# A change to a kernel

A Trainium2 kernel in raw Bass. Each change is traced through the code before it is run; then its result is given, and at the end why.

## The inputs

From the reference program:

~~~python
kernel_name = 'mk_vit_tower_d1_tok_img768_r4_afa6cb'
~~~

The reference program's inputs, by name, type and shape:

~~~text
x: float32 [8, 3, 128, 128]
L0_tok_ln_gamma: float32 [3840]
L0_tok_ln_beta: float32 [3840]
L0_tok_w: float32 [3840, 192]
L0_tok_b: float32 [192]
L0_attn_qkv_w: float32 [576, 192]
L0_attn_qkv_b: float32 [576]
L0_attn_out_w: float32 [192, 192]
L0_attn_out_b: float32 [192]
L0_ffn_router_w: float32 [8, 192]
L0_ffn_w1: float32 [8, 192, 768]
L0_ffn_b1: float32 [8, 768]
L0_ffn_w2: float32 [8, 768, 192]
L0_ffn_b2: float32 [8, 192]
~~~

## The kernel

This version passes the check below. Parts that the changes do not touch are left out, as marked.

~~~python
from contextlib import ExitStack
import concourse.bass as bass
from concourse import mybir
F32 = mybir.dt.float32
F32R = mybir.dt.float32r
U32 = mybir.dt.uint32
ALU = mybir.AluOpType
ACT = mybir.ActivationFunctionType
AX_X = mybir.AxisListType.X
P = 128
PATCH = 16
LN_EPS = 1e-5
HEADS = 12
STRIDE = 8
NEG = -1e30
def vit_tower(nc, x, tok_gamma, tok_beta, tok_w, tok_b, qkv_w, qkv_b, out_w, out_b,
              router_w, w1, b1, w2, b2, out):
    B, C, IMG, _ = x.shape
    D = tok_w.shape[1]
    E, _, F = w1.shape
    GRID = IMG // PATCH
    S = GRID * GRID
    T = B * S
    TT = T // P
    HD = D // HEADS
    NK = S // STRIDE
    SHIFTS = 5
    FEAT = SHIFTS * C * PATCH * PATCH
    QR = PATCH // 2
    REM = D - P
    FC = F // P
    SPAN = 3 * D + D + E
    OUT0, ROUT0 = 3 * D, 4 * D
    WROWS = 96
    HALO = 112
    NX = 8
    LMH = 2 * D + 2
    HIGH0 = D + 2
    STAGE = 2 * F + FC * D
    assert (D, HD, S, T, E, F) == (192, 16, 64, 512, 8, 768)
    with ExitStack() as ctx:
        def sb(name, shape, dt=F32):
            return ctx.enter_context(nc.sbuf_tensor(name, shape, dt))
        def sem(name):
            return ctx.enter_context(nc.semaphore(name))
        ps = ctx.enter_context(nc.psum_tensor("ps", [P, 8, 512], F32))
        BAND0 = 160
        band = sb("band", [P, 432])
        from_right = sb("from_right", [P, P])
        from_left = sb("from_left", [P, P])
        ident = band[:, BAND0:BAND0 + P]
        ones_f = sb("ones_f", [P, P])
        ones_r = sb("ones_r", [P, P], F32R)
        neg_half = sb("neg_half", [P, 4])
        euler = sb("euler", [P, TT, E])
        group = sb("group", [P, 16])
        group8 = sb("group8", [P, 8])
        tri = sb("tri", [P, NK, 8])
        tri_p = sb("tri_p", [P, NK, 8])
        near = sb("near", [P, 2, 16])
        mask = sb("mask", [P, NK + 2])
        head_of_row = sb("head_of_row", [P, 8])
        head_of_key = sb("head_of_key", [P, HEADS])
        key_rep = sb("key_rep", [S, B, NK, HEADS])
        v_s = sb("v_s", [S, D])
        iota_e = sb("iota_e", [P, E])
        early = sb("early", [P, C * QR * IMG + 2 * GRID * HALO])
        img = early[:, 0:C * QR * IMG].rearrange("p (c q w) -> p c q w", c=C, q=QR)
        halo_g = early[:, C * QR * IMG:].rearrange("p (k w r) -> p k w r", k=2, w=GRID)
        gb_nat = sb("gb_nat", [P, 2, 3, SHIFTS * C])
        gb = sb("gb", [P, 2, SHIFTS, 3 * C])
        gb_halo = sb("gb_halo", [P, 2, 2])
        shifted = sb("shifted", [P, SHIFTS * 2 * C * D])
        wsh = shifted[:, :].rearrange("p (s h n) -> p s h n", s=SHIFTS, h=2)
        merge = sb("merge", [P, (2 * C + 4) * D])
        w_sum = merge[:, 0:2 * C * D].rearrange("p (h c n) -> p h c n", h=2, c=C)
        w_halo = merge[:, 2 * C * D:(2 * C + 2) * D].rearrange("p (k n) -> p k n", k=2)
        wm_halo = merge[:, (2 * C + 2) * D:].rearrange("p (k n) -> p k n", k=2)
        big_r = sb("big_r", [P, 2 * NX * T], F32R)
# ... lines 80 to 85 left out
        W1H, W1L, W1R, W2S = 0, F, 2 * F, 3 * F
        wsplit = [sb(f"wsplit{i}", [P, 3 * F + FC * 2 * D], F32R) for i in range(2)]
        wlmh = wsplit[1][:, 0:NX * LMH].rearrange("p (k n) -> p k n", k=NX)
        stage0 = sb("stage0", [P, STAGE])
        staged = [stage0[:, :], early[:, 0:STAGE]]
# ... lines 91 to 125 left out
        G, TG = 2, 2 * P
        kb = early[:, STAGE:STAGE + 8 * D].rearrange("p (t s n) -> p t s n", t=TT, s=2)
        qb = raw[:, 4 * D:8 * D].rearrange("p (t n) -> p t n", t=TT)
        prod = halo[:, 0:4 * D].rearrange("p (r s n) -> p r s n", r=2, s=2)
        part_sum = [a.rearrange("p (r t n) -> p r t n", r=2, t=2) for a in (halo[:, 4 * D:8 * D], raw[:, 8 * D:12 * D])]
        ptsb = halo[0:WROWS, 3 * T:4 * T]
        qt = sq[:, 0, :, :]
        kts = sq[:, 1, 0, 0:2 * S].rearrange("p (k n) -> p k n", k=2)
        kbd_a = sq[:, 1, 1, :].rearrange("p (b g j) -> p b g j", b=B, g=8)
        kbd_b = sq[:, 2, 0, 0:B * 4 * NK].rearrange("p (b g j) -> p b g j", b=B, g=4)
        NS = NK + 2
        sc = sb("sc", [P, TT, NS, HEADS])
        pr = sb("pr", [P, TT, NS, HEADS])
        mx = sb("mx", [P, TT, HEADS])
        den = sb("den", [P, TT, HEADS])
        rden = sb("rden", [P, TT, HEADS])
        ao = merge[:, 0:TT * 2 * P].rearrange("p (t n) -> p t n", t=TT)
        aot = big_r[:, 0:4 * T].rearrange("p (k t) -> p k t", k=4)
        h2 = merge[:, TT * 2 * P:TT * (2 * P + D)].rearrange("p (t n) -> p t n", t=TT)
        acc = h2
        n2t = big_r[:, 4 * T:8 * T].rearrange("p (k t) -> p k t", k=4)
        g_hi = big_r[:, 8 * T:12 * T].rearrange("p (k t) -> p k t", k=4)
        g_lo = big_r[:, 12 * T:16 * T].rearrange("p (k t) -> p k t", k=4)
        NG = 4
        gf = early[:, STAGE:STAGE + NG * T].rearrange("p (k t) -> p k t", k=NG)
        lg = sb("lg", [P, TT, E])
        ex = sb("ex", [P, TT, E])
        top = sb("top", [P, TT, 8])
        topi = sb("topi", [P, TT, 8], U32)
        topf = sb("topf", [P, TT, 8])
        oh = sb("oh", [P, 2, TT, E])
        gs = sb("gs", [P, 2, TT])
        gates = sb("gates", [P, TT, E])
        gt = halo[0:E, 0:T].rearrange("e (t p) -> e t p", t=TT)
        lgt = halo[0:E, T:2 * T]
        d_img, d_gb, d_halo_w = sem("d_img"), sem("d_gb"), sem("d_halo_w")
        d_wsh = [[sem(f"d_wsh{half}_{s}") for s in range(SHIFTS)] for half in range(2)]
        d_bqk, c_edge, c_pick, s_wdup = sem("d_bqk"), sem("c_edge"), sem("c_pick"), sem("s_wdup")
        d_rows, d_small = sem("d_rows"), sem("d_small")
        d_stage = [sem("d_stage0"), sem("d_stage1")]
        d_out = sem("d_out")
        c_halo0, c_gath0, c_pool, c_band, c_shiftm, c_ones, c_mask = (
            sem(n) for n in ("c_halo0", "c_gath0", "c_pool", "c_band", "c_shiftm", "c_ones", "c_mask"))
        s_gbps, s_gb, s_m, s_gather = sem("s_gbps"), sem("s_gb"), sem("s_m"), sem("s_gather")
        s_xt, s_xhi, s_xlo, s_xsq, s_sqsum = (sem(n) for n in ("s_xt", "s_xhi", "s_xlo", "s_xsq", "s_sqsum"))
        s_ht, s_hcopy, s_hedge, s_hhi, s_hlo, s_hsq = (
            sem(n) for n in ("s_ht", "s_hcopy", "s_hedge", "s_hhi", "s_hlo", "s_hsq"))
        s_merge, s_whi, s_wlo = sem("s_merge"), sem("s_whi"), sem("s_wlo")
        s_watps, s_wathi, s_watlo = sem("s_watps"), sem("s_wathi"), sem("s_watlo")
        s_beta, s_emb, s_sumsq = sem("s_beta"), sem("s_emb"), sem("s_sumsq")
        s_stat, s_pow, s_u, s_urow = sem("s_stat"), sem("s_pow"), sem("s_u"), sem("s_urow")
        s_t1, s_t2, s_h = sem("s_t1"), sem("s_t2"), sem("s_h")
        s_bn, s_mv, s_ve, s_rs, s_n = (sem(n) for n in ("s_bn", "s_mv", "s_ve", "s_rs", "s_n"))
        s_hb, s_vssb = sem("s_hb"), sem("s_vssb")
        s_tile = [sem(f"s_tile{c}") for c in range(C)]
        s_nt, s_nhi, s_nlo = sem("s_nt"), sem("s_nhi"), sem("s_nlo")
# ... lines 182 to 190 left out
        s_n2t, s_n2hi, s_n2lo = sem("s_n2t"), sem("s_n2hi"), sem("s_n2lo")
        s_rt, s_gmax, s_gsub, s_gexp, s_gtop, s_gidx, s_goh, s_gden, s_gate = (
            sem(n) for n in ("s_rt", "s_gmax", "s_gsub", "s_gexp", "s_gtop", "s_gidx", "s_goh", "s_gden", "s_gate"))
        s_gtps, s_gt, s_b2, s_acc0 = sem("s_gtps"), sem("s_gt"), sem("s_b2"), sem("s_acc0")
        s_mm1, s_gelu, s_ghi, s_glo, s_mm2 = (sem(n) for n in ("s_mm1", "s_gelu", "s_ghi", "s_glo", "s_mm2"))
        s_w1hi, s_w2hi, s_w1lo, s_w2lo = (sem(n) for n in ("s_w1hi", "s_w2hi", "s_w1lo", "s_w2lo"))
        s_acc = sem("s_acc")
# ... lines 198 to 206 left out
        XB = [1, 2, 3, 4, 5, 6]
        HB = [1, 2, 3, 4]
        WB = [5, 6, 5, 6]
# ... lines 210 to 212 left out
        NTB, QB, KB, VB, SB = (5, 6), 7, 6, (6, 0, 1, 2), 7
        PTB, PVB, ATB, OB, N2B = (6, 2), (0, 1), (3, 4), (5, 6), (7, 4)
        RB = 5
        LAG = 3
        HPB = [0, 1, 2, 3]
        GTB = HPB[(2 * FC - LAG - 1) % 4]
        AB = [4, 5, 6, 7]
        WGROUPS = [(0, 0, 4, 0), (1, 0, 4, 0), (0, 4, 4, 384), (1, 4, 4, 384)]
        XGROUPS = 2 * C
        def gather_halo(eng, k):
            px = img.rearrange("p c q (w x) -> p w c q x", x=PATCH)
            g = nc.vector
            q_edge = QR - 1 if k == 0 else 0
            g.tensor_copy(halo_g[:, k, 1:GRID, 0:3 * QR].rearrange("p w (c q) -> p w c q", c=C),
                          px[:, 0:GRID - 1, :, :, PATCH - 1]).then_inc(s_gather, 1)
            g.tensor_copy(halo_g[:, k, 0:GRID - 1, 3 * QR:6 * QR].rearrange("p w (c q) -> p w c q", c=C),
                          px[:, 1:GRID, :, :, 0]).then_inc(s_gather, 1)
            g.tensor_copy(halo_g[:, k, :, 64:HALO].rearrange("p w (c x) -> p w c x", c=C),
                          px[:, :, :, q_edge, :]).then_inc(s_gather, 1)
        GATHERS = 3
        def retile(copy_op, c):
            copy_op(tiles[c], img[:, c].rearrange("p q (w x) -> p w q x", x=PATCH)).then_inc(s_tile[c], 1)
        def by_near_p(engine, g, s):
            ts = slice(2 * g, 2 * g + 2)
            return engine.tensor_tensor(part_sum[g][:, s].rearrange("p t (g d) -> p t g d", d=HD),
                                        kv[:, ts, s, D:].rearrange("p t (g d) -> p t g d", d=HD),
                                        pr[:, ts, NK + s].unsqueeze(3).broadcast_to([P, 2, HEADS, HD]), ALU.mult)
        def split_low(pool, e, slot):
            st, ws = staged[slot], wsplit[slot]
            pool.wait_ge(s_w1hi, e * 2 + 1)
            nc.gpsimd.tensor_tensor(ws[:, W1L:W1L + F], st[:, 0:F], ws[:, W1H:W1H + F].bitcast(F32),
                                    ALU.subtract).then_inc(s_w1m, 1)
            pool.wait_ge(s_w1m, e + 1)
            pool.wait_ge(s_w1hi, e * 2 + 2)
            nc.gpsimd.tensor_tensor(ws[REM:P, W1R:W1R + F], st[REM:P, F:2 * F],
                                    ws[REM:P, W1R:W1R + F].bitcast(F32), ALU.subtract).then_inc(s_w1lo, 1)
            pool.wait_ge(s_w1lo, e + 1)
            pool.wait_ge(s_w2hi, e * 2 + 2)
            w2v = ws[:, W2S:].rearrange("p (c n) -> p c n", c=FC)
            nc.gpsimd.tensor_tensor(w2v[:, :, 0:D], st[:, 2 * F:].rearrange("p (c n) -> p c n", c=FC),
                                    w2v[:, :, D:].bitcast(F32), ALU.subtract).then_inc(s_w2lo, 1)
        def copy(o, a):
            return nc.scalar.activation(o, a, ACT.Copy)
        def split_high(slot, part):
            st, ws = staged[slot], wsplit[slot]
            if part < 2:
                to = (W1H, W1R)[part]
                copy(ws[:, to:to + F], st[:, part * F:(part + 1) * F]).then_inc(s_w1hi, 1)
            else:
                c = slice((part - 2) * FC // 2, (part - 1) * FC // 2)
                copy(ws[:, W2S:].rearrange("p (c n) -> p c n", c=FC)[:, c, D:],
                     st[:, 2 * F:].rearrange("p (c n) -> p c n", c=FC)[:, c]).then_inc(s_w2hi, 1)
        def small_dmas(sp):
            def every(ap):
                return ap.unsqueeze(0).broadcast_to([P, ap.shape[0]])
# ... lines 268 to 278 left out
        SMALL_DMAS, BQK_DMAS = 4, 5
        def triple(dst, x_of, w_of, x_stationary):
            order = ((0, 0), (0, 1), (1, 0), (2, 2), (3, 2)) if x_stationary else \
                ((0, 0), (1, 0), (0, 1), (2, 2), (3, 2))
            for n, (a, b) in enumerate(order):
                lhs, rhs = (x_of(a), w_of(b)) if x_stationary else (w_of(b), x_of(a))
                mm = nc.tensor.matmul(dst, lhs, rhs, start=(n == 0), stop=(n == 4))
            return mm
        HALO_W_DMAS = 3 * C
        def load_expert(sp, e, slot):
            st = staged[slot]
            w1e, w2e = w1[bass.ds(e, 1)], w2[bass.ds(e, 1)]
            sp.dma_start(st[:, 0:F], w1e[:, 0:P, :].rearrange("o p f -> (o p) f")).then_inc(d_stage[slot], 16)
            for half in range(2):
                sp.dma_start(st[half * REM:half * REM + REM, F:2 * F],
                             w1e[:, P:D, :].rearrange("o p f -> (o p) f")).then_inc(d_stage[slot], 16)
            sp.dma_start(st[:, 2 * F:].rearrange("p (c n) -> p c n", c=FC),
                         w2e.rearrange("o (c p) n -> (o p) c n", p=P)).then_inc(d_stage[slot], 16)
        STAGE_DMAS = 4
        @block.sync
        def _(sp):
# ... lines 300 to 303 left out
            OFF = [0, 1, -1, PATCH, -PATCH]
# ... lines 305 to 336 left out
        def _(pool):
            nc.gpsimd.memset(gb_nat[:, :, 2, :], 1.0).then_inc(c_ones, 1)
            step = [0]
            def then(ins):
                step[0] += 1
                ins.then_inc(c_pool, 1)
                pool.wait_ge(c_pool, step[0])
# ... lines 344 to 362 left out
            nc.gpsimd.memset(ones_f[:], 1.0).then_inc(c_ones, 1)
            nc.gpsimd.memset(euler[:], 2.718281828459045).then_inc(c_euler, 1)
            nc.gpsimd.memset(neg_half[:], -0.5).then_inc(c_ones, 1)
            nc.gpsimd.memset(nt[:, :, 0:NT0].bitcast(F32), 0.0).then_inc(c_ones, 1)
# ... lines 367 to 390 left out
            then(nc.gpsimd.tensor_tensor(tri_p[:], tri[:],
                                         group8[:, :].unsqueeze(1).broadcast_to([P, NK, 8]), ALU.mult))
            then(nc.gpsimd.memset(near[:], 0.0))
            then(nc.gpsimd.affine_select(out=near[:], in_=near[:], compare_op=ALU.not_equal, fill=NEG,
# ... lines 395 to 410 left out
            def rstd(which, g):
                pool.wait_ge(s_ve, which * G + g + 1)
                nc.gpsimd.tensor_tensor(rs[:, which, 2 * g:2 * g + 2], ve[:, which, 2 * g:2 * g + 2],
                                        neg_half[:, 0:2], ALU.pow).then_inc(s_rs, 1)
            pool.wait_ge(c_ones, 4)
            for g in range(G):
                ts = slice(2 * g, 2 * g + 2)
                pool.wait_ge(s_stat, g + 1)
                nc.gpsimd.tensor_tensor(st4[:, 5, ts], st4[:, 4, ts], neg_half[:, ts], ALU.pow).then_inc(s_pow, 1)
                if g == 0:
                    rstd(0, 0)
            rstd(0, 1)
            pool.wait_ge(d_rows, 16 * 3)
            for t in range(TT):
                pool.wait_ge(s_kvsb, 3 * t + 3)
                nc.gpsimd.tensor_tensor(kb[:, t], kv[:, t, :, 0:D],
                                        qkvb_row[:, D:2 * D].unsqueeze(1).broadcast_to([P, 2, D]),
                                        ALU.add).then_inc(s_kb, 1)
                if t == TT - 1:
                    pool.wait_ge(s_exp, 1)
                    by_near_p(nc.gpsimd, 0, 1).then_inc(s_nvp, 1)
            pool.wait_ge(s_h, TT)
            pool.wait_ge(s_watps, 4)
            nc.gpsimd.tensor_tensor(hb[:], h[:], outb_row[:, :].unsqueeze(1).broadcast_to([P, TT, D]),
                                    ALU.add).then_inc(s_hb, 1)
            pool.wait_ge(s_exp, 2)
            by_near_p(nc.gpsimd, 1, 1).then_inc(s_nvp, 1)
            rstd(1, 0)
            rstd(1, 1)
            pool.wait_ge(c_euler, 1)
            pool.wait_ge(s_gsub, 1)
            nc.gpsimd.tensor_tensor(ex[:], euler[:], lg[:], ALU.pow).then_inc(s_gexp, 1)
            split_low(pool, 1, 1)
            with pool.Fori(1, E // 2) as i:
                for slot in range(2):
                    split_low(pool, i * 2 + slot, slot)
        @block.scalar
        def _(act):
            gv = tok_gamma.rearrange("(h p k) -> p h k", h=2, k=SHIFTS * C)
            bv = tok_beta.rearrange("(h p k) -> p h k", h=2, k=SHIFTS * C)
            act.dma_start(gb_nat[:, :, 0, :], gv).then_inc(d_gb, 16)
            act.dma_start(gb_nat[:, :, 1, :], bv).then_inc(d_gb, 16)
            act.wait_ge(d_img, 16 * B)
            retile(copy, 1)
            for g in range(XGROUPS):
                c, wh = g // 2, g % 2
                act.wait_ge(s_xt, g + 1)
                src = ps[:, XB[g], :].rearrange("p (w r k) -> p k r w", w=4, k=2)
                for out_t, s_done in ((xh, s_xhi), (sq, s_xsq))[c == C - 1:]:
                    if out_t is xh:
                        dst = xh[:, c:2 * C:C, :]
                    else:
                        dst = sq[:, c]
                    dst = dst.rearrange("p k (r w) -> p k r w", w=GRID)[:, :, :, 4 * wh:4 * wh + 4]
                    nc.scalar.activation(dst, src, ACT.Copy if out_t is xh else ACT.Square).then_inc(s_done, 1)
            for k in range(2):
# ... lines 467 to 499 left out
            def high_parts(g, ps_ready, banks, dst, done):
                act.wait_ge(ps_ready, g + 1)
                copy(dst[:, 0:4:2, g * TG:(g + 1) * TG],
                     ps[:, banks[g], :].rearrange("p (k t) -> p k t", k=2)).then_inc(done, 1)
            def transposed_q(g):
                cols = slice(g * TG, (g + 1) * TG)
                act.wait_ge(s_qt, g + 1)
                nc.scalar.activation(qt[:, 0, cols], ps[:, QB, 0:TG], ACT.Identity, bias=bqk[:, 0:1]).then_inc(s_qtsb, 1)
                nc.scalar.activation(qt[0:REM, 1, cols], ps[0:REM, QB, TG:2 * TG], ACT.Identity,
                                     bias=bqk[0:REM, 1:2]).then_inc(s_qtsb, 1)
            def token_major(t):
                b0 = 3 * (t % 2)
                act.wait_ge(s_tok, t + 1)
                copy(kv[:, t, 0], ps[:, b0, 0:2 * D]).then_inc(s_kvsb, 1)
                copy(kv[:, t, 1], ps[:, b0 + 1, 0:2 * D]).then_inc(s_kvsb, 1)
                copy(qtok[:, t], ps[:, b0 + 2, 0:D]).then_inc(s_kvsb, 1)
            def exponentials(g):
                act.wait_ge(s_sub, g + 1)
                nc.scalar.activation(pr[:, 2 * g:2 * g + 2], sc[:, 2 * g:2 * g + 2], ACT.Exp,
                                     scale=float(HD) ** -0.5).then_inc(s_exp, 1)
            def transposed_p(g):
                act.wait_ge(s_ptps, g + 1)
                copy(ptsb[:, g * TG:(g + 1) * TG], ps[0:WROWS, PTB[g], 0:TG]).then_inc(s_pt, 1)
# ... lines 523 to 542 left out
            for g in range(G):
                high_parts(g, s_n2t, N2B, n2t, s_n2hi)
            act.wait_ge(s_rl, 2)
            copy(lgt[:], ps[0:E, RB, :]).then_inc(s_rlsb, 1)
            def pair(i, last):
                for j in range(2 * FC):
                    k, f, slot = i * (2 * FC) + j, j % FC, j // FC
                    act.wait_ge(s_mm1, k + 1)
                    nc.scalar.activation(gf[:, j % NG], ps[:, HPB[j % 4], :], ACT.Gelu,
                                         bias=b1t[:, bass.ds(k, 1)]).then_inc(s_gelu, 1)
# ... lines 553 to 564 left out
        def _(pe):
# ... lines 566 to 569 left out
            def shift(n):
                return band[:, BAND0 + n:BAND0 + n + P]
# ... lines 572 to 615 left out
            def rows(ch):
                return slice(0, P if ch < 2 * C else HALO)
            def embed(ch, t):
                tok = slice(t * P, (t + 1) * P)
                nc.tensor.matmul(ps[:, EMB0 + t, 0:LMH], xh[rows(ch), ch, tok], wlmh[rows(ch), ch, :],
                                 start=(ch == 0), stop=False)
                return nc.tensor.matmul(ps[:, EMB0 + t, D:LMH], xl[rows(ch), ch, tok], wlmh[rows(ch), ch, D:],
                                        start=False, stop=(ch == NX - 1))
            def weight_sums(ch):
                return nc.tensor.matmul(ps[:, UB, 0:LMH], ones_r[rows(ch), :], wlmh[rows(ch), ch, :],
                                        start=(ch == 0), stop=(ch == NX - 1))
# ... lines 627 to 689 left out
            def transposes(g, src, ready, count, banks, done):
                for n in range(2):
                    t = 2 * g + n
                    pe.wait_ge(ready, count(t))
                    for r in range(2):
                        mm = nc.tensor.transpose(ps[:, banks[g], r * TG + n * P:r * TG + (n + 1) * P],
                                                 src[:, t, r * P:(r + 1) * P], ident)
                mm.then_inc(done, 1)
            pe.wait_ge(s_watlo, 4)
            pe.wait_ge(s_wathi, 5)
            def nx(cols):
                return lambda a: nt[:, a, cols]
            def wx_(cols):
                return lambda b: wat[:, b, cols]
            def transposed_q(g):
                cols = slice(NT0 + g * TG, NT0 + (g + 1) * TG)
                triple(ps[:, QB, 0:TG], nx(cols), wx_(slice(0, P)), False)
                triple(ps[:, QB, TG:2 * TG], nx(cols), wx_(slice(P, 2 * P)), False).then_inc(s_qt, 1)
            def token_major(t):
                b0 = 3 * (t % 2)
                if t >= 2:
                    pe.wait_ge(s_kvsb, 3 * (t - 1))
                own = slice(NT0 + t * P, NT0 + (t + 1) * P)
                before = slice(NT0 + t * P - 1, NT0 + (t + 1) * P - 1)
                triple(ps[:, b0, 0:2 * D], nx(own), wx_(slice(D, 3 * D)), True)
                triple(ps[:, b0 + 1, 0:2 * D], nx(before), wx_(slice(D, 3 * D)), True)
                triple(ps[:, b0 + 2, 0:D], nx(own), wx_(slice(0, D)), True).then_inc(s_tok, 1)
            transposes(0, n1, s_n, lambda t: 2 * t + 2, NTB, s_nt)
            pe.wait_ge(s_stat, 1)
            pe.wait_ge(s_urow, 2)
# ... lines 720 to 722 left out
            pe.wait_ge(s_h, TT)
            transposes(1, n1, s_n, lambda t: 2 * t + 2, NTB, s_nt)
            token_major(0)
            token_major(1)
# ... lines 727 to 730 left out
            strided = slice(NT0, NT0 + T, STRIDE)
            triple(ps[:, KB, 0:S], nx(strided), wx_(slice(D, D + P)), False)
            triple(ps[:, KB, S:2 * S], nx(strided), wx_(slice(D + P, D + 2 * P)), False)
            triple(ps[0:S, KB, 2 * S:2 * S + D], nx(strided), wx_(slice(2 * D, 3 * D)), True).then_inc(s_kst, 1)
            token_major(2)
            pe.wait_ge(s_qtsb, 4)
# ... lines 737 to 769 left out
            for g in range(G):
                transposes(g, ao, s_ao, lambda t: t // 2 + 1, ATB, s_at)
                pe.wait_ge(s_ahi, g + 1)
                pe.wait_ge(s_alo, g + 1)
                for n in range(2):
                    tok = slice((2 * g + n) * P, (2 * g + n + 1) * P)
                    mm = triple(ps[:, OB[g], n * D:(n + 1) * D], lambda a: aot[:, a, tok],
                                wx_(slice(OUT0, OUT0 + D)), True)
                mm.then_inc(s_op, 1)
            offs = (W1H, W1L, W1R)
            def layer1(i, j):
                ws = wsplit[j // FC]
                c0 = (j % FC) * P
                if j % FC == 0:
                    pe.wait_ge(s_w1m, i * 2 + j // FC + 1)
                    pe.wait_ge(s_w1lo, i * 2 + j // FC + 1)
                triple(ps[:, HPB[j % 4], :], lambda a: n2t[:, a, :],
                       lambda b: ws[:, offs[b] + c0:offs[b] + c0 + P], False).then_inc(s_mm1, 1)
            def layer2(i, j):
                f, slot = j % FC, j // FC
                w2c = wsplit[slot][:, W2S + f * 2 * D:W2S + (f + 1) * 2 * D]
                if f == 0:
                    pe.wait_ge(s_w2lo, i * 2 + slot + 1)
                pe.wait_ge(s_glo, i * (2 * FC) + j + 1)
                for t in range(TT):
                    tok = slice(t * P, (t + 1) * P)
                    if f == 0:
                        pe.wait_ge(s_acc, (i * 2 + slot) * TT + t + 1)
                    nc.tensor.matmul(ps[:, AB[t], 0:2 * D], g_hi[:, j % NG, tok], w2c,
                                     start=(f == 0), stop=False)
                    nc.tensor.matmul(ps[:, AB[t], D:2 * D], g_lo[:, j % NG, tok], w2c[:, D:],
                                     start=False, stop=(f == FC - 1)).then_inc(s_mm2, 1)
            pe.wait_ge(s_w1m, 1)
            pe.wait_ge(s_w1lo, 1)
            for g in range(G):
                transposes(g, n2, s_n, lambda t: 2 * TT + 2 * t + 2, N2B, s_n2t)
                cols = slice(g * TG, (g + 1) * TG)
                pe.wait_ge(s_n2hi, g + 1)
                pe.wait_ge(s_n2lo, g + 1)
                triple(ps[0:E, RB, cols], lambda a: n2t[:, a, cols], wx_(slice(ROUT0, ROUT0 + E)), False)\
                    .then_inc(s_rl, 1)
                for j in range(LAG):
                    mm = triple(ps[:, HPB[j], cols], lambda a: n2t[:, a, cols],
                                lambda b: wsplit[0][:, offs[b] + j * P:offs[b] + (j + 1) * P], False)
                    if g == 1:
                        mm.then_inc(s_mm1, 1)
            pe.wait_ge(s_rlsb, 1)
            for t in range(TT):
                mm = nc.tensor.transpose(ps[:, 7, t * E:(t + 1) * E], lgt[:, t * P:(t + 1) * P], ident[0:E, 0:E])
            mm.then_inc(s_rt, 1)
            def gated_biases():
                for t in range(TT):
                    nc.tensor.matmul(ps[:, HPB[t // 2], (t % 2) * D:(t % 2 + 1) * D], gt[:, t], b2sb[:],
                                     start=True, stop=True).then_inc(s_b2, 1)
            def steps(i, last):
                for j in range(2 * FC):
                    if j % FC == FC - 1:
                        layer2(i, j)
                    if j + LAG < 2 * FC:
                        layer1(i, j + LAG)
                    elif not last:
                        layer1(i + 1, j + LAG - 2 * FC)
                    if j % FC < FC - 1:
                        layer2(i, j)
                    if last and j == 2 * FC - LAG - 1:
                        pe.wait_ge(s_gate, 1)
                        for t in range(TT):
                            mm = nc.tensor.transpose(ps[0:E, HPB[j % 4], t * P:(t + 1) * P], gates[:, t], ident)
                        mm.then_inc(s_gtps, 1)
                    if last and j == 2 * FC - LAG:
                        pe.wait_ge(s_gt, 1)
                        gated_biases()
            with pe.Fori(0, E // 2 - 1) as i:
                steps(i, False)
            steps(E // 2 - 1, True)
        @block.vector
        def _(dve):
            def tt(o, a, b, op):
                return nc.vector.tensor_tensor(o, a, b, op)
# ... lines 849 to 859 left out
            dve.wait_ge(s_gb, 2)
            nc.vector.tensor_reduce(mcol[:], gb[:, :, :, 6:8].rearrange("p h s k -> p h k s"), AX_X,
                                    ALU.add).then_inc(s_m, 1)
            dve.wait_ge(s_m, 1)
            nc.vector.tensor_copy(wlmh[:, 0:2 * C, D:D + 2].rearrange("p (h c) k -> p h c k", h=2),
                                  mcol[:, :, :].unsqueeze(2).broadcast_to([P, 2, C, 2])).then_inc(s_m, 1)
            dve.wait_ge(c_ones, 4)
            nc.vector.tensor_copy(wlmh[0:HALO, 2 * C:NX, D:D + 2],
# ... lines 868 to 875 left out
            for g in range(XGROUPS):
# ... lines 877 to 879 left out
                def part(tensor):
                    return tensor[:, c:2 * C:C, :].rearrange("p k (r w) -> p k r w", w=GRID)[
                        :, :, :, 4 * wh:4 * wh + 4]
# ... lines 883 to 885 left out
                dve.wait_ge(s_xhi, g + 1)
                tt(part(xl), src, part(xh).bitcast(F32), ALU.subtract).then_inc(s_xlo, 1)
            dve.wait_ge(s_gbps, 2)
            nc.vector.tensor_copy(gb_halo[0:HALO].rearrange("p k g -> p (k g)"),
                                  ps[0:HALO, BETAB, 0:4]).then_inc(s_gb, 1)
            for half in range(2):
                for s in range(SHIFTS):
                    dve.wait_ge(d_wsh[half][s], 16)
                    for c in range(C):
# ... lines 895 to 897 left out
                        if s == 0:
                            ins = nc.vector.tensor_scalar(dst, src, gam, None, ALU.mult)
                        else:
                            dve.wait_ge(s_merge, half * C * SHIFTS + (s - 1) * C + c + 1)
                            ins = nc.vector.scalar_tensor_tensor(out=dst, in0=src, scalar=gam, in1=dst,
                                                                 op0=ALU.mult, op1=ALU.add)
                        ins.then_inc(s_merge, 1)
                if half == 1:
                    dve.wait_ge(d_halo_w, 16 * HALO_W_DMAS)
                    for k in range(2):
                        nc.vector.tensor_scalar(wm_halo[0:HALO, k], w_halo[0:HALO, k], gb_halo[0:HALO, k, 0:1],
                                                None, ALU.mult).then_inc(s_merge, 1)
                dve.wait_ge(s_whi, half + 1)
                ch = slice(half * C, half * C + C)
                tt(wlmh[:, ch, 0:D], w_sum[:, half], wlmh[:, ch, HIGH0:].bitcast(F32),
                   ALU.subtract).then_inc(s_wlo, 1)
                if half == 0:
                    dve.wait_ge(s_hhi, 1)
                    tt(xl[0:HALO, 2 * C:NX], x_halo[0:HALO], xh[0:HALO, 2 * C:NX].bitcast(F32),
                       ALU.subtract).then_inc(s_hlo, 1)
            dve.wait_ge(s_whi, 3)
            ch = slice(2 * C, NX)
            tt(wlmh[0:HALO, ch, 0:D], wm_halo[0:HALO], wlmh[0:HALO, ch, HIGH0:].bitcast(F32),
               ALU.subtract).then_inc(s_wlo, 1)
            n_chain = [0]
            def link(ins):
                n_chain[0] += 1
                ins.then_inc(s_dve, 1)
                dve.wait_ge(s_dve, n_chain[0])
            dve.wait_ge(c_mask, E)
            link(nc.vector.tensor_reduce(mask[:, 0:NK], tri_p[:], AX_X, ALU.add))
            link(nc.vector.tensor_reduce(mask[:, NK:], near[:], AX_X, ALU.min))
            def small_low_parts(groups):
                for n in groups:
                    rem, _, _, col = WGROUPS[n]
                    width = 384 if col == 0 else SPAN - 384
                    dve.wait_ge(s_wathi, n + 1 + (n == 3))
                    rows = slice(REM, P) if rem else slice(0, P)
                    tt(wat[rows, 2 if rem else 1, col:col + width], ps[rows, WB[n], 0:width],
                       wat[rows, 2 if rem else 0, col:col + width].bitcast(F32), ALU.subtract).then_inc(s_watlo, 1)
            def beta_rows(s, count):
                last = C - 1
                for half, c, before in ((1, last, 2), (1, 0, 4), (0, last, 2), (1, 1, 4)):
                    src, bet = wsh[:, s, half, c * D:(c + 1) * D], gb[:, half, s, C + c:C + c + 1]
                    if s == 0 and half == 1:
                        ins = nc.vector.tensor_scalar(w_beta[:, c], src, bet, None, ALU.mult)
                    else:
                        dve.wait_ge(s_wbeta, count + 1 - before)
                        ins = nc.vector.scalar_tensor_tensor(out=w_beta[:, c], in0=src, scalar=bet, in1=w_beta[:, c],
                                                             op0=ALU.mult, op1=ALU.add)
                    ins.then_inc(s_wbeta, 1)
                    count += 1
# ... lines 950 to 961 left out
            def bias():
                dve.wait_ge(s_beta, 1)
                dve.wait_ge(d_rows, 16 * 3)
                link(tt(bias_row[:], ps[:, BETAB, 0:D], tokb_row[:], ALU.add))
                tt(bias_row[:], ps[:, BETAB, BETA0:BETA0 + D], bias_row[:], ALU.add).then_inc(s_urow, 1)
            def patch_statistics(g):
                ts = slice(2 * g, 2 * g + 2)
                dve.wait_ge(s_emb, g + 2)
                link(nc.vector.tensor_scalar(st4[:, 0, ts].unsqueeze(2), ps[:, EMB0 + 2 * g:EMB0 + 2 * g + 2, D:D + 1],
                                             -1.0 / FEAT, None, ALU.mult))
                dve.wait_ge(s_meansq, 1)
                link(tt(st4[:, 2, ts], st4[:, 0, ts], st4[:, 0, ts], ALU.mult))
                link(tt(st4[:, 3, ts], st4[:, 1, ts], st4[:, 2, ts], ALU.subtract))
                nc.vector.tensor_scalar(st4[:, 4, ts], st4[:, 3, ts], LN_EPS, None, ALU.add).then_inc(s_stat, 1)
            def less_mean(g):
                for t in (2 * g, 2 * g + 1):
                    nc.vector.scalar_tensor_tensor(out=t_a[:, t], in0=u_sum[:], scalar=st4[:, 0, t:t + 1],
                                                   in1=ps[:, EMB0 + t, HIGH0:LMH], op0=ALU.mult,
                                                   op1=ALU.add).then_inc(s_t1, 1)
                for t in (2 * g, 2 * g + 1):
                    dve.wait_ge(s_t1, t + 1)
                    tt(t_a[:, t], t_a[:, t], ps[:, EMB0 + t, 0:D], ALU.add).then_inc(s_t2, 1)
            def embedding(g):
                dve.wait_ge(s_pow, g + 1)
                for t in (2 * g, 2 * g + 1):
                    dve.wait_ge(s_t2, t + 1)
                    nc.vector.scalar_tensor_tensor(out=h[:, t], in0=t_a[:, t], scalar=st4[:, 5, t:t + 1],
                                                   in1=bias_row[:], op0=ALU.mult, op1=ALU.add).then_inc(s_h, 1)
            def statistics(which, g, src, ready, count):
                for t in (2 * g, 2 * g + 1):
                    dve.wait_ge(ready, count(t))
                    nc.vector.bn_stats(bn[:, which, t], src[:, t]).then_inc(s_bn, 1)
                for t in (2 * g, 2 * g + 1):
                    dve.wait_ge(s_bn, which * TT + t + 1)
                    nc.vector.bn_aggr(mv[:, which, t], bn[:, which, t]).then_inc(s_mv, 1)
                dve.wait_ge(s_mv, which * TT + 2 * g + 2)
                nc.vector.tensor_scalar(ve[:, which, 2 * g:2 * g + 2].unsqueeze(2), mv[:, which, 2 * g:2 * g + 2, 1:2],
                                        LN_EPS, None, ALU.add).then_inc(s_ve, 1)
            def normalised(which, g, src, dst):
                dve.wait_ge(s_rs, which * G + g + 1)
                for t in (2 * g, 2 * g + 1):
                    for o, a, n in ((0, 0, D), (D, P, REM)):
                        nc.vector.tensor_scalar(dst[:, t, o:o + n], src[:, t, a:a + n], mv[:, which, t, 0:1],
                                                rs[:, which, t:t + 1], ALU.subtract, ALU.mult).then_inc(s_n, 1)
            def low_parts(g, hi_ready, banks, dst, done):
                dve.wait_ge(hi_ready, g + 1)
                cols = slice(g * TG, (g + 1) * TG)
                tt(dst[:, 1:4:2, cols], ps[:, banks[g], :].rearrange("p (k t) -> p k t", k=2),
                   dst[:, 0:4:2, cols].bitcast(F32), ALU.subtract).then_inc(done, 1)
            patch_statistics(0)
            dve.wait_ge(s_beta, 1)
# ... lines 1013 to 1015 left out
            embedding(0)
            statistics(0, 0, h, s_h, lambda t: t + 1)
            patch_statistics(1)
            less_mean(1)
            normalised(0, 0, h, n1)
            embedding(1)
            low_parts(0, s_nhi, NTB, nt[:, :, NT0:], s_nlo)
            statistics(0, 1, h, s_h, lambda t: t + 1)
            normalised(0, 1, h, n1)
            low_parts(1, s_nhi, NTB, nt[:, :, NT0:], s_nlo)
            def near_scores(t):
                dve.wait_ge(s_kvsb, 3 * t + 3)
                tt(qb[:, t], qtok[:, t], qkvb_row[:, 0:D], ALU.add).then_inc(s_qb, 1)
                dve.wait_ge(s_qb, t + 1)
                dve.wait_ge(s_kb, t + 1)
                r = t % 2
                tt(prod[:, r], kb[:, t], qb[:, t].unsqueeze(1).broadcast_to([P, 2, D]),
                   ALU.mult).then_inc(s_prod, 1)
                dve.wait_ge(s_prod, t + 1)
                nc.vector.tensor_reduce(sc[:, t, NK:],
                                        prod[:, r].rearrange("p s (g d) -> p s g d", d=HD), AX_X,
                                        ALU.add).then_inc(s_near, 1)
            def key_blocks():
                dve.wait_ge(s_ktsb, 2)
                for kbd, m, n, gs_ in ((kbd_a, P, 0, 8), (kbd_b, REM, 1, 4)):
                    tt(kbd[0:m],
                       kts[0:m, n].rearrange("p (b j) -> p b j", b=B).unsqueeze(2).broadcast_to([m, B, gs_, NK]),
                       head_of_row[0:m, 0:gs_].unsqueeze(1).unsqueeze(3).broadcast_to([m, B, gs_, NK]),
                       ALU.mult).then_inc(s_kbd, 1)
            def v_blocks(n):
                dve.wait_ge(s_vps, n + 1)
                tt(vbd[0:WROWS, 2 * n:2 * n + 2].rearrange("p b (g d) -> p b g d", d=HD),
                   ps[0:WROWS, VB[n], 0:2 * D].rearrange("p (b g d) -> p b g d", b=2, d=HD),
                   head_of_key[0:WROWS, :].unsqueeze(1).unsqueeze(3).broadcast_to([WROWS, 2, HEADS, HD]),
                   ALU.mult).then_inc(s_vbd, 1)
            def scores(g):
                ts = slice(2 * g, 2 * g + 2)
                m4 = mask[:, :].unsqueeze(1).unsqueeze(3).broadcast_to([P, 2, NS, HEADS])
                dve.wait_ge(s_sps, 1)
                dve.wait_ge(s_near, 2 * g + 2)
# ... lines 1056 to 1058 left out
                dve.wait_ge(s_sc, 2 * g + 2)
                nc.vector.tensor_reduce(mx[:, ts], sc[:, ts].rearrange("p t s g -> p t g s"), AX_X,
                                        ALU.max).then_inc(s_mx, 1)
                dve.wait_ge(s_mx, g + 1)
                tt(sc[:, ts], sc[:, ts], mx[:, ts].unsqueeze(2).broadcast_to([P, 2, NS, HEADS]),
                   ALU.subtract).then_inc(s_sub, 1)
            def near_values(g):
                ts = slice(2 * g, 2 * g + 2)
                acc_g = part_sum[g]
                dve.wait_ge(s_exp, g + 1)
                nc.vector.tensor_reduce(den[:, ts], pr[:, ts].rearrange("p t s g -> p t g s"), AX_X,
                                        ALU.add).then_inc(s_den, 1)
                by_near_p(nc.vector, g, 0).then_inc(s_nv, 1)
                dve.wait_ge(s_den, g + 1)
                nc.vector.reciprocal(rden[:, ts], den[:, ts]).then_inc(s_rden, 1)
                dve.wait_ge(s_nv, 2 * g + 1)
                dve.wait_ge(s_nvp, g + 1)
                tt(acc_g[:, 0], acc_g[:, 0], acc_g[:, 1], ALU.add).then_inc(s_nv, 1)
            def outputs(g):
# ... lines 1078 to 1084 left out
                dve.wait_ge(s_rden, g + 1)
                link(tt(acc_g[:, 0].rearrange("p t (g d) -> p t g d", d=HD),
                        acc_g[:, 1].rearrange("p t (g d) -> p t g d", d=HD),
                        rden[:, ts].unsqueeze(3).broadcast_to([P, 2, HEADS, HD]), ALU.mult))
                bias_v = qkvb_row[:, 2 * D:].unsqueeze(1).broadcast_to([P, 2, D])
                tt(ao[:, ts, 0:D], acc_g[:, 0], bias_v, ALU.add)
                tt(ao[:, ts, D:], acc_g[:, 0, :, P:D], bias_v[:, :, P:D], ALU.add).then_inc(s_ao, 1)
# ... lines 1092 to 1097 left out
            v_blocks(1)
            v_blocks(2)
            v_blocks(3)
            near_scores(3)
            scores(1)
            near_values(0)
            outputs(0)
            near_values(1)
            low_parts(0, s_ahi, ATB, aot, s_alo)
            outputs(1)
            def residual(g):
                dve.wait_ge(s_hb, 1)
                dve.wait_ge(s_op, g + 1)
                ts = slice(2 * g, 2 * g + 2)
                tt(h2[:, ts], hb[:, ts], ps[:, OB[g], 0:2 * D].rearrange("p (t n) -> p t n", t=2),
                   ALU.add).then_inc(s_h2, 1)
                statistics(1, g, h2, s_h2, lambda t: t // 2 + 1)
            residual(0)
            low_parts(1, s_ahi, ATB, aot, s_alo)
            normalised(1, 0, h2, n2)
            residual(1)
            low_parts(0, s_n2hi, N2B, n2t, s_n2lo)
            normalised(1, 1, h2, n2)
            low_parts(1, s_n2hi, N2B, n2t, s_n2lo)
            def logits():
                dve.wait_ge(s_rt, 1)
                nc.vector.tensor_copy(lg[:, :, :], ps[:, 7, 0:TT * E].rearrange("p (t e) -> p t e", t=TT))\
                    .then_inc(s_acc, TT)
                dve.wait_ge(s_acc, TT)
                link(nc.vector.tensor_reduce(gs[:, 0], lg[:], AX_X, ALU.max))
                tt(lg[:], lg[:], gs[:, 0].unsqueeze(2).broadcast_to([P, TT, E]), ALU.subtract).then_inc(s_gsub, 1)
            def two_largest():
                dve.wait_ge(s_gexp, 1)
                for t in range(TT):
                    nc.vector.max(top[:, t], ex[:, t]).then_inc(s_gtop, 1)
                for t in range(TT):
                    dve.wait_ge(s_gtop, t + 1)
                    nc.vector.max_index(topi[:, t], top[:, t], ex[:, t]).then_inc(s_gidx, 1)
                dve.wait_ge(s_gidx, TT)
                link(nc.vector.tensor_copy(topf[:], topi[:]))
            def gate_values():
                iota3 = iota_e[:, :].unsqueeze(1).broadcast_to([P, TT, E])
                for n in range(2):
                    link(tt(oh[:, n], iota3, topf[:, :, n:n + 1].broadcast_to([P, TT, E]), ALU.is_equal))
                    link(tt(oh[:, n], oh[:, n], top[:, :, n:n + 1].broadcast_to([P, TT, E]), ALU.mult))
                link(tt(oh[:, 0], oh[:, 0], oh[:, 1], ALU.add))
                link(tt(gs[:, 0], top[:, :, 0], top[:, :, 1], ALU.add))
                link(nc.vector.reciprocal(gs[:, 1], gs[:, 0]))
                tt(gates[:], oh[:, 0], gs[:, 1].unsqueeze(2).broadcast_to([P, TT, E]), ALU.mult).then_inc(s_gate, 1)
                dve.wait_ge(s_gate, 1)
            def add_biases():
                dve.wait_ge(s_gtps, 1)
                nc.vector.tensor_copy(gt[:], ps[0:E, GTB, :].rearrange("e (t p) -> e t p", t=TT)).then_inc(s_gt, 1)
                for t in range(TT):
                    dve.wait_ge(s_b2, t // 2 * 2 + 2)
                    tt(acc[:, t], acc[:, t], ps[:, HPB[t // 2], (t % 2) * D:(t % 2 + 1) * D],
                       ALU.add).then_inc(s_b2add, 1)
                dve.wait_ge(s_b2add, TT)
            def low_hidden(i, j):
                dve.wait_ge(s_ghi, i * (2 * FC) + j + 1)
                tt(g_lo[:, j % NG], gf[:, j % NG], g_hi[:, j % NG].bitcast(F32), ALU.subtract).then_inc(s_glo, 1)
            def add_expert(e):
                for t0 in range(0, TT, 2):
                    for t in (t0, t0 + 1):
                        dve.wait_ge(s_mm2, e * (FC * TT) + (FC - 1) * TT + t + 1)
                        nc.vector.scalar_tensor_tensor(out=t_a[:, t], in0=ps[:, AB[t], 0:D],
                                                       scalar=gates[:, t, bass.ds(e, 1)], in1=acc[:, t],
                                                       op0=ALU.mult, op1=ALU.add).then_inc(s_evl, 1)
                    for t in (t0, t0 + 1):
                        dve.wait_ge(s_evl, e * TT + t + 1)
                        nc.vector.scalar_tensor_tensor(out=acc[:, t], in0=ps[:, AB[t], D:2 * D],
                                                       scalar=gates[:, t, bass.ds(e, 1)], in1=t_a[:, t],
                                                       op0=ALU.mult, op1=ALU.add).then_inc(s_acc, 1)
            def pair(i, last):
                for slot in range(2):
                    for j in range(LAG, FC + LAG):
                        if j == FC + LAG - 2:
                            if last and slot == 1:
                                add_biases()
                            add_expert(i * 2 + slot)
                        if not (last and slot == 1 and j >= FC):
                            low_hidden(i, slot * FC + j)
            low_hidden(0, 0)
            logits()
            low_hidden(0, 1)
            two_largest()
            low_hidden(0, 2)
            gate_values()
            with dve.Fori(0, E // 2 - 1) as i:
                pair(i, False)
            pair(E // 2 - 1, True)
_INS = ["x", "L0_tok_ln_gamma", "L0_tok_ln_beta", "L0_tok_w", "L0_tok_b", "L0_attn_qkv_w", "L0_attn_qkv_b",
        "L0_attn_out_w", "L0_attn_out_b", "L0_ffn_router_w", "L0_ffn_w1", "L0_ffn_b1", "L0_ffn_w2", "L0_ffn_b2"]
def kernel(**inputs):
    import numpy as np
    import concourse.bacc as bacc
    from concourse.bass_utils import run_bass_kernel_spmd
    nc = bacc.Bacc("TRN2", target_bir_lowering=False, num_devices=1)
    arrays, args = {}, []
    for name in _INS:
        a = np.ascontiguousarray(inputs[name])
        arrays[f"in_{name}"] = a
        args.append(nc.dram_tensor(f"in_{name}", a.shape, mybir.dt.from_np(a.dtype), kind="ExternalInput").ap())
    b = inputs["x"].shape[0]
    d = inputs["L0_tok_w"].shape[1]
    s = (inputs["x"].shape[2] // PATCH) ** 2
    out = nc.dram_tensor("out", (b, s, d), F32, kind="ExternalOutput").ap()
    vit_tower(nc, *args, out)
    r = run_bass_kernel_spmd(nc, [arrays], core_ids=[0])
    return r.results[0]["out"]
~~~

## The check

Each version is built for the chip and then run in the instruction-level simulator with its race detector on. The run must end, and the outputs must be finite and agree with the reference within bounds. A version can fail by a data race, a semaphore race, a deadlock, NaN or inf, wrong values, a read of memory that it has not written, or a refusal by the build. The simulator fills memory that was never written with NaN and refuses most reads of bytes that still belong to an earlier tile.

## Change 1, to the kernel above

~~~diff
--- before.py
+++ after.py
@@ -52,7 +52,7 @@
         ones_f = sb("ones_f", [P, P])
         ones_r = sb("ones_r", [P, P], F32R)
         neg_half = sb("neg_half", [P, 4])
-        euler = sb("euler", [P, TT, E])
+        euler = sb("euler", [P, TT])
         group = sb("group", [P, 16])
         group8 = sb("group8", [P, 8])
         tri = sb("tri", [P, NK, 8])
@@ -149,12 +149,11 @@
         NG = 4
         gf = early[:, STAGE:STAGE + NG * T].rearrange("p (k t) -> p k t", k=NG)
         lg = sb("lg", [P, TT, E])
-        ex = sb("ex", [P, TT, E])
         top = sb("top", [P, TT, 8])
         topi = sb("topi", [P, TT, 8], U32)
         topf = sb("topf", [P, TT, 8])
         oh = sb("oh", [P, 2, TT, E])
-        gs = sb("gs", [P, 2, TT])
+        gs = sb("gs", [P, 4, TT])
         gates = sb("gates", [P, TT, E])
         gt = halo[0:E, 0:T].rearrange("e (t p) -> e t p", t=TT)
         lgt = halo[0:E, T:2 * T]
@@ -439,7 +438,7 @@
             rstd(1, 1)
             pool.wait_ge(c_euler, 1)
             pool.wait_ge(s_gsub, 1)
-            nc.gpsimd.tensor_tensor(ex[:], euler[:], lg[:], ALU.pow).then_inc(s_gexp, 1)
+            nc.gpsimd.tensor_tensor(gs[:, 1], euler[:], gs[:, 0], ALU.pow).then_inc(s_gexp, 1)
             split_low(pool, 1, 1)
             with pool.Fori(1, E // 2) as i:
                 for slot in range(2):
@@ -808,11 +807,9 @@
                 pe.wait_ge(s_n2lo, g + 1)
                 triple(ps[0:E, RB, cols], lambda a: n2t[:, a, cols], wx_(slice(ROUT0, ROUT0 + E)), False)\
                     .then_inc(s_rl, 1)
-                for j in range(LAG):
-                    mm = triple(ps[:, HPB[j], cols], lambda a: n2t[:, a, cols],
-                                lambda b: wsplit[0][:, offs[b] + j * P:offs[b] + (j + 1) * P], False)
-                    if g == 1:
-                        mm.then_inc(s_mm1, 1)
+                mm = triple(ps[:, HPB[0], cols], lambda a: n2t[:, a, cols],
+                            lambda b: wsplit[0][:, offs[b]:offs[b] + P], False)
+            mm.then_inc(s_mm1, 1)
             pe.wait_ge(s_rlsb, 1)
             for t in range(TT):
                 mm = nc.tensor.transpose(ps[:, 7, t * E:(t + 1) * E], lgt[:, t * P:(t + 1) * P], ident[0:E, 0:E])
@@ -1119,31 +1116,31 @@
             low_parts(0, s_n2hi, N2B, n2t, s_n2lo)
             normalised(1, 1, h2, n2)
             low_parts(1, s_n2hi, N2B, n2t, s_n2lo)
-            def logits():
+            def two_largest():
                 dve.wait_ge(s_rt, 1)
                 nc.vector.tensor_copy(lg[:, :, :], ps[:, 7, 0:TT * E].rearrange("p (t e) -> p t e", t=TT))\
                     .then_inc(s_acc, TT)
                 dve.wait_ge(s_acc, TT)
-                link(nc.vector.tensor_reduce(gs[:, 0], lg[:], AX_X, ALU.max))
-                tt(lg[:], lg[:], gs[:, 0].unsqueeze(2).broadcast_to([P, TT, E]), ALU.subtract).then_inc(s_gsub, 1)
-            def two_largest():
-                dve.wait_ge(s_gexp, 1)
                 for t in range(TT):
-                    nc.vector.max(top[:, t], ex[:, t]).then_inc(s_gtop, 1)
+                    nc.vector.max(top[:, t], lg[:, t]).then_inc(s_gtop, 1)
+                dve.wait_ge(s_gtop, TT)
+                tt(gs[:, 0], top[:, :, 1], top[:, :, 0], ALU.subtract).then_inc(s_gsub, 1)
+            def their_experts():
                 for t in range(TT):
-                    dve.wait_ge(s_gtop, t + 1)
-                    nc.vector.max_index(topi[:, t], top[:, t], ex[:, t]).then_inc(s_gidx, 1)
+                    nc.vector.max_index(topi[:, t], top[:, t], lg[:, t]).then_inc(s_gidx, 1)
                 dve.wait_ge(s_gidx, TT)
                 link(nc.vector.tensor_copy(topf[:], topi[:]))
-            def gate_values():
                 iota3 = iota_e[:, :].unsqueeze(1).broadcast_to([P, TT, E])
                 for n in range(2):
                     link(tt(oh[:, n], iota3, topf[:, :, n:n + 1].broadcast_to([P, TT, E]), ALU.is_equal))
-                    link(tt(oh[:, n], oh[:, n], top[:, :, n:n + 1].broadcast_to([P, TT, E]), ALU.mult))
-                link(tt(oh[:, 0], oh[:, 0], oh[:, 1], ALU.add))
-                link(tt(gs[:, 0], top[:, :, 0], top[:, :, 1], ALU.add))
-                link(nc.vector.reciprocal(gs[:, 1], gs[:, 0]))
-                tt(gates[:], oh[:, 0], gs[:, 1].unsqueeze(2).broadcast_to([P, TT, E]), ALU.mult).then_inc(s_gate, 1)
+            def gate_values():
+                dve.wait_ge(s_gexp, 1)
+                link(nc.vector.tensor_scalar(gs[:, 0], gs[:, 1], 1.0, None, ALU.add))
+                link(nc.vector.reciprocal(gs[:, 2], gs[:, 0]))
+                link(tt(gs[:, 3], gs[:, 1], gs[:, 2], ALU.mult))
+                for n in range(2):
+                    link(tt(oh[:, n], oh[:, n], gs[:, 2 + n].unsqueeze(2).broadcast_to([P, TT, E]), ALU.mult))
+                tt(gates[:], oh[:, 0], oh[:, 1], ALU.add).then_inc(s_gate, 1)
                 dve.wait_ge(s_gate, 1)
             def add_biases():
                 dve.wait_ge(s_gtps, 1)
@@ -1178,9 +1175,9 @@
                         if not (last and slot == 1 and j >= FC):
                             low_hidden(i, slot * FC + j)
             low_hidden(0, 0)
-            logits()
+            two_largest()
             low_hidden(0, 1)
-            two_largest()
+            their_experts()
             low_hidden(0, 2)
             gate_values()
             with dve.Fori(0, E // 2 - 1) as i:
~~~

### Trace

1. The hunks, in order.
 - `euler` shrinks from [P, TT, E] to [P, TT].
 - `ex` goes. `gs` grows from [P, 2, TT] to [P, 4, TT].
 - GpSimd's power now reads `gs[:, 0]` and writes `gs[:, 1]`, still between `s_gsub` and `s_gexp`.
 - TensorE's prologue in the `for g in range(G)` loop: `for j in range(LAG)` with three triples into `HPB[0..2]` and three `s_mm1` increments becomes one triple into `HPB[0]` and, after the loop, one `mm.then_inc(s_mm1, 1)`.
 - VectorE: `logits`, `two_largest` and `gate_values` become `two_largest`, `their_experts` and `gate_values`; semaphores `s_acc`, `s_gtop`, `s_gsub`, `s_gidx`, `s_gexp`, `s_gate`, `s_dve`.
 - The calls between `low_hidden(0, 0..2)` are renamed to match.

2. Shapes of the power. `nc.gpsimd.memset(euler[:], 2.718281828459045)` fills all of [P, 4] and increments `c_euler`; the pool waits `c_euler` 1. `gs[:, 1]`, `euler[:]` and `gs[:, 0]` are all [128, 4] in SBUF, so GpSimd touches no PSUM. Is `gs[:, 0]` written first? `two_largest` writes it with `tt(gs[:, 0], top[:, :, 1], top[:, :, 0], ALU.subtract).then_inc(s_gsub, 1)`, and `pool.wait_ge(s_gsub, 1)` stands before the power. Closed.

3. New VectorE order in `two_largest`. The copy into `lg` increments `s_acc` by 4 and `dve.wait_ge(s_acc, TT)` follows, so each `max` reads landed data. Four `max` increments bring `s_gtop` to 4, and `dve.wait_ge(s_gtop, TT)` precedes the subtract. The Trainium skill's VectorE page warns that the drain does not make a same-engine read after write safe; here a semaphore wait is present. `max_index` reads `lg` and `top`, both covered by those waits. `lg` is no longer overwritten by a subtract, so the indices refer to the plain logits.

4. `gate_values`. Could `gs[:, 0]` be overwritten while GpSimd still reads it? `dve.wait_ge(s_gexp, 1)` comes before `link(nc.vector.tensor_scalar(gs[:, 0], gs[:, 1], 1.0, ...))`, and the increment rides on the power itself. Then row 2 = 1/(1+r), row 3 = r/(1+r), each through `link`, which waits `s_dve` at the running count. For n = 0 the one-hot is multiplied by row 2, for n = 1 by row 3; both links finish before the add into `gates`. With r = e^(l2 − l1), these are the normalised top-two weights. The exponent is at most 0, so nothing overflows. The gates hold.

5. Now the prologue of layer 1. `LAG = 3` is printed outside the diff and stays 3. Which j does the main loop compute? In `steps(i, last)`: `if j + LAG < 2 * FC: layer1(i, j + LAG)`. With FC = 6, trip j = 0 issues `layer1(0, 3)`, trip 1 `layer1(0, 4)`, trip 8 `layer1(0, 11)`; trips 9 to 11 issue `layer1(i + 1, 0..2)` unless last. So j = 1 and j = 2 of pair 0 were to come from the prologue. The new prologue writes only `wsplit[0][:, offs[b]:offs[b] + P]` into `HPB[0]`, that is j = 0. No printed line computes j = 1, 2 of pair 0.

6. What do the consumers do? ScalarE's `pair`: for each j, k = 12i + j, `act.wait_ge(s_mm1, k + 1)`, then Gelu of `ps[:, HPB[j % 4], :]`. First trips: k = 0 needs 1, met by the prologue. k = 1 needs 2, met by `layer1(0, 3)`, and then Gelu reads bank 1, which holds whatever earlier phases left there. k = 2 needs 3, met by `layer1(0, 4)` after `layer2(0, 0)`, and reads bank 2, also old.

7. Does that old data raise a race or an unwritten read at once? TensorE's earlier writes to banks 1 and 2 precede the counted matmuls in program order, and the skill's TensorE page says matmuls complete in that order. `XB = [1, 2, 3, 4, 5, 6]` shows ScalarE reading all 512 columns of those banks earlier, so the bytes have been written. `layer1(0, 5)` overwrites bank 1 only after `layer2(0, 1)` waited `s_glo` 2, past Gelu 1. `layer1(0, 6)` overwrites bank 2 after `s_glo` 3. So neither a race nor an unwritten read follows; the hidden blocks of those two chunks are simply wrong.

8. A middle trip, to see whether the lowered count stops earlier. After trip j's `layer1` of pair 0, `s_mm1` is j + 2. `layer2(0, j)` needs Gelu j, i.e. `s_mm1` j + 1: met. At j = 5, `layer2` comes first: it needs 6, and 1 + 5 = 6 is there. At j = 11, `layer2(0, 11)` needs 12, and 1 + 11 = 12. On VectorE, `low_hidden(0, 6)` stands before `add_expert(0)` and needs 7, given by `layer1(0, 8)` right after `layer2(0, 5)`; `layer2(0, 5)` itself needs only `s_glo` 6. It runs on through the loop. The left-out lines of ScalarE's `pair` may hold other waits on these counters; they could only stop it sooner.

9. Last pair, i = 3. Increments before it: 1 + 3 × 12 = 37. Trips 0 to 8 issue `layer1(3, 3..11)`: nine more, 46 in all. Old total: 3 + 36 + 9 = 48, matching 48 Gelus. New total 46.
 - Trip 9: `layer2(3, 9)` needs Gelu k = 45, `s_mm1` 46: met, exactly.
 - Trip 10: `layer2(3, 10)` waits `s_glo` 3·12 + 10 + 1 = 47. That comes from `low_hidden(3, 10)`, which waits `s_ghi` 47, after Gelu k = 46, which waits `s_mm1` 47.
 - `layer1` is not called for trips 9 to 11 when `last`, so 47 never comes.
 ScalarE sits on `s_mm1`, VectorE on `s_ghi`, TensorE on `s_glo`.

10. Correction check on bank reuse before that point. The gate transposes at trip 8 go to `HPB[0]`, whose `layer1(3, 8)` data was read by Gelu 44 before `layer2(3, 8)`. `gated_biases` at trip 9 writes banks 0 and 1; `layer2(3, 9)` had waited past Gelu 45, and `s_gt` covers VectorE's copy of bank 0. No conflict there.

11. Weighing. Two faults come from the one hunk: wrong chunks 1 and 2 of expert 0, and two missing `s_mm1` increments. The missing increments stop the run on every schedule before outputs can be compared, so the wrong values would not be reported. The router rewrite is sound. The forecast is a hang in the last pair.

Verdict before the run: it deadlocks (chance of passing: 2 in 100).

### Result

The version deadlocked.

~~~text
DeadlockException: Deadlock detected!
simulate(): machine quiescent with 51 timeline(s) still parked — deadlock:
  core 0 I-145: parked on SemWait { wait: SyncWait { sync_type: semaphore, id: 225, ant_name: Some("s_acc"), wait_mode: sem_ge_imm, wait_value: Some(33), wait_reg: None }, receive_overhead_ns: 0 }
  core 0 I-1542: parked on SemWait { wait: SyncWait { sync_type: semaphore, id: 213, ant_name: Some("s_gt"), wait_mode: sem_ge_imm, wait_value: Some(1), wait_reg: None }, receive_overhead_ns: 29 }
  core 0 I-2208: parked on SemWait { wait: SyncWait { sync_type: semaphore, id: 218, ant_name: Some("s_ghi"), wait_mode: sem_ge_imm, wait_value: Some(47
~~~

## Trying a fix

Steps 5 and 9 found it. `s_ghi` 47 is `low_hidden(3, 10)`; `s_gt` 1 is TensorE in trip 9, since `add_biases` follows `low_hidden(3, 11)`. `s_acc` 33 awaits expert 7's sum, and there the message is cut. Chunks 1 and 2 need computing and counting; after the router's transposes suffices.

~~~diff
--- before.py
+++ after.py
@@ -815,4 +815,6 @@
                 mm = nc.tensor.transpose(ps[:, 7, t * E:(t + 1) * E], lgt[:, t * P:(t + 1) * P], ident[0:E, 0:E])
             mm.then_inc(s_rt, 1)
+            for j in range(1, LAG):
+                layer1(0, j)
             def gated_biases():
                 for t in range(TT):
~~~

`layer1(0, 1)` and `layer1(0, 2)` fill banks 1 and 2 and add two to `s_mm1`, which ends at 1 + 2 + 36 + 9 = 48 for 48 Gelus. Both group waits on `n2t` and the wait for expert 0's weights stand before them, and `s_rlsb` depends on neither. The short prologue and the new router stay. The remaining risk is an error in the router rewrite that the hang hid, or one in left-out lines. Chance of passing: 90 in 100.

The patched version passed the check.

The pass confirms that both chunks are computed and counted: `s_mm1` reaches 48 for 48 Gelus. One sentence of the try is wrong: the message is cut within its `s_ghi` line, not at `s_acc` 33. The patched version was not run on a chip. The patch cures the fault and adds no wait. The one-chunk prologue per half and the router rewrite both stay. Restoring the `for j in range(LAG)` loop would mend it too, but would give up that shorter prologue. No run tested the router hunks alone.

## Why change 1 failed

The rule comes from the code: a wait for at least a count passes only once increments that add up to that count have arrived, from instructions that can run before it passes. Before the change, the prologue's `LAG` triples supplied the first three chunks of pair 0 and their counts, which `steps` never supplies, as it starts at `layer1(i, j + LAG)`. A chip would stop too, since nothing else printed raises `s_mm1`; the failing version was not run there.

The trace in hindsight. The forecast of a deadlock in the last pair was right, and the count in step 9 decided it.

Step 9 is false in "TensorE on `s_glo`": TensorE stops earlier, in trip 9, at `pe.wait_ge(s_gt, 1)`. The `layer2(3, 10)` wait is never issued, and the `gated_biases` writes of step 10 are not reached in the failing version.

The result settles step 8's doubt that left-out ScalarE waits might stop the run sooner. The second fault, the stale chunks 1 and 2 of expert 0, follows from the code, but the failing version never got as far as a comparison of outputs. The patched version computes both chunks, and its outputs agreed with the reference.

To carry over. When a prologue that fills a software pipeline is shortened, check that every skipped index is still computed elsewhere, and total the semaphore's increments through the last trip, where the steady loop no longer feeds it.
